# Ordering of the last node block's high-part copy against the first edge-sum blocks on ScalarE

A Trainium2 kernel in Tile, reviewed for correctness before it was run.

## The reference

~~~python
import numpy as np
import jax
import jax.numpy as jnp
def _softmax(x, axis=-1):
    return jax.nn.softmax(x, axis=axis)
def _gelu(x):
    return jax.nn.gelu(x, approximate=True)
def _silu(x):
    return jax.nn.silu(x)
def _sigmoid(x):
    return jax.nn.sigmoid(x)
def _layernorm(x, axis=-1, eps=1e-5):
    m = jnp.mean(x, axis=axis, keepdims=True)
    v = jnp.var(x, axis=axis, keepdims=True)
    return (x - m) / jnp.sqrt(v + eps)
def _scatter_add(tgt, idx, src, axis=0):
    return tgt.at[idx].add(src)
def _segment_sum(src, seg, n):
    return jax.ops.segment_sum(src, seg, n)
kernel_name = 'mk_adj_preln_d2_adj_1024_ccf1ec'
def setup_inputs(seed: int = 0):
    np.random.seed(seed)
    _w = jnp.asarray
    def _rec_inputs():
        import jax
        import jax.numpy as jnp
        _gk = jax.random.key(seed)
        x = 0.5 + 0.2887 * jax.random.normal(jax.random.fold_in(_gk, 1), (3327, 1024), jnp.float32)
        _a = jax.random.bernoulli(jax.random.fold_in(_gk, 2), 0.00480914, (3327, 3327))
        _a = jnp.logical_or(_a, jnp.swapaxes(_a, -1, -2))
        _a = jnp.logical_or(_a, jnp.eye(3327, dtype=bool))
        _af = _a.astype(jnp.float32)
        _af = _af * jax.random.uniform(jax.random.fold_in(_gk, 3), (3327, 3327), jnp.float32, 0.05, 1)
        adj = _af
        return x, adj
    x, adj = _rec_inputs()
    def _L0_gnn_setup():
        import jax, jax.numpy as jnp
        import numpy as np
        NBITS = 4
        N_NODES = 8192
        IN_F = 1024
        OUT_F = 1024
        def _act_quant(x, alpha, b):
            n = float(2 ** b - 1)
            xd = x / alpha
            xc = jnp.minimum(xd, 1.0)
            xq = jnp.round(xc * n) / n
            return xq * alpha
        def _weight_quant(w, alpha, b):
            n = float(2 ** b - 1)
            wd = w / alpha
            wc = jnp.clip(wd, -1.0, 1.0)
            wq = jnp.round(jnp.abs(wc) * n) / n * jnp.sign(wc)
            return wq * alpha
        key = jax.random.key(seed)
        k1, k2, k3 = jax.random.split(key, 3)
        stdv = 1.0 / np.sqrt(OUT_F)
        inp = {'input': jax.random.uniform(k1, (N_NODES, IN_F), dtype=jnp.float32), 'adj': jax.random.uniform(k2, (N_NODES, N_NODES), dtype=jnp.float32), 'adj_scaling_factor': jnp.float32(2.0), 'weight': jax.random.uniform(k3, (IN_F, OUT_F), minval=-stdv, maxval=stdv, dtype=jnp.float32), 'wgt_alpha': jnp.float32(3.0), 'act_alpha': jnp.float32(1.0), 'act_alpha2': jnp.float32(1.0)}
        return inp
    _L0_gnn_all = _L0_gnn_setup()
    _L0_gnn_in = {k: v for k, v in _L0_gnn_all.items() if k in ('adj_scaling_factor', 'weight', 'wgt_alpha', 'act_alpha', 'act_alpha2', )}
    del _L0_gnn_all
    def _L1_gnn_setup():
        import jax, jax.numpy as jnp
        import numpy as np
        ALPHA = 0.2
        NEG = -9000000000000000.0
        N, NFEAT, NHID, NHEADS = (4096, 1024, 64, 8)
        EMB = NHID * NHEADS
        key = jax.random.key(seed)
        ks = jax.random.split(key, 16)
        x = jax.random.normal(ks[0], (N, NFEAT), dtype=jnp.float32)
        adj = (jax.random.uniform(ks[1], (N, N)) < 0.01).astype(jnp.float32)
        adj = jnp.maximum(adj, jnp.eye(N, dtype=jnp.float32))
        s = 0.05
        W = jax.random.normal(ks[2], (NHEADS, NFEAT, NHID), dtype=jnp.float32) * s
        a1 = jax.random.normal(ks[3], (NHEADS, NHID), dtype=jnp.float32) * s
        a2 = jax.random.normal(ks[4], (NHEADS, NHID), dtype=jnp.float32) * s
        W1 = jax.random.normal(ks[5], (EMB // 2, EMB), dtype=jnp.float32) * s
        b1 = jnp.zeros((EMB // 2,), dtype=jnp.float32)
        W2 = jax.random.normal(ks[6], (NFEAT // 4, EMB // 2), dtype=jnp.float32) * s
        b2 = jnp.zeros((NFEAT // 4,), dtype=jnp.float32)
        W3 = jax.random.normal(ks[7], (NFEAT // 2, NFEAT // 4), dtype=jnp.float32) * s
        b3 = jnp.zeros((NFEAT // 2,), dtype=jnp.float32)
        W4 = jax.random.normal(ks[8], (NFEAT, NFEAT // 2), dtype=jnp.float32) * s
        b4 = jnp.zeros((NFEAT,), dtype=jnp.float32)
        return {'x': x, 'adj': adj, 'W': W, 'a1': a1, 'a2': a2, 'W1': W1, 'b1': b1, 'W2': W2, 'b2': b2, 'W3': W3, 'b3': b3, 'W4': W4, 'b4': b4}
    _L1_gnn_all = _L1_gnn_setup()
    _L1_gnn_in = {k: v for k, v in _L1_gnn_all.items() if k in ('W', 'a1', 'a2', 'W1', 'b1', 'W2', 'b2', 'W3', 'b3', 'W4', 'b4', )}
    del _L1_gnn_all
    return {
        "x": x,
        "adj": adj,
        "L0_gnn_adj_scaling_factor": _L0_gnn_in["adj_scaling_factor"],
        "L0_gnn_weight": _L0_gnn_in["weight"],
        "L0_gnn_wgt_alpha": _L0_gnn_in["wgt_alpha"],
        "L0_gnn_act_alpha": _L0_gnn_in["act_alpha"],
        "L0_gnn_act_alpha2": _L0_gnn_in["act_alpha2"],
        "L1_gnn_W": _L1_gnn_in["W"],
        "L1_gnn_a1": _L1_gnn_in["a1"],
        "L1_gnn_a2": _L1_gnn_in["a2"],
        "L1_gnn_W1": _L1_gnn_in["W1"],
        "L1_gnn_b1": _L1_gnn_in["b1"],
        "L1_gnn_W2": _L1_gnn_in["W2"],
        "L1_gnn_b2": _L1_gnn_in["b2"],
        "L1_gnn_W3": _L1_gnn_in["W3"],
        "L1_gnn_b3": _L1_gnn_in["b3"],
        "L1_gnn_W4": _L1_gnn_in["W4"],
        "L1_gnn_b4": _L1_gnn_in["b4"],
    }
def reference(x, adj, L0_gnn_adj_scaling_factor, L0_gnn_weight, L0_gnn_wgt_alpha, L0_gnn_act_alpha, L0_gnn_act_alpha2, L1_gnn_W, L1_gnn_a1, L1_gnn_a2, L1_gnn_W1, L1_gnn_b1, L1_gnn_W2, L1_gnn_b2, L1_gnn_W3, L1_gnn_b3, L1_gnn_W4, L1_gnn_b4):
    import jax
    import jax.numpy as jnp
    def _L0_gnn_ref(input, adj, adj_scaling_factor, weight, wgt_alpha, act_alpha, act_alpha2):
        import jax, jax.numpy as jnp
        import numpy as np
        NBITS = 4
        N_NODES = 8192
        IN_F = 1024
        OUT_F = 1024
        def _act_quant(x, alpha, b):
            n = float(2 ** b - 1)
            xd = x / alpha
            xc = jnp.minimum(xd, 1.0)
            xq = jnp.round(xc * n) / n
            return xq * alpha
        def _weight_quant(w, alpha, b):
            n = float(2 ** b - 1)
            wd = w / alpha
            wc = jnp.clip(wd, -1.0, 1.0)
            wq = jnp.round(jnp.abs(wc) * n) / n * jnp.sign(wc)
            return wq * alpha
        bit = NBITS
        wb = bit - 1
        mean = jax.lax.stop_gradient(jnp.mean(weight))
        std = jax.lax.stop_gradient(jnp.std(weight, ddof=1))
        w_norm = (weight - mean) / std
        weight_q = _weight_quant(w_norm, wgt_alpha, wb)
        x = _act_quant(input, act_alpha, bit)
        wgt_delta = wgt_alpha / (2 ** (bit - 1) - 1)
        act_delta = act_alpha / (2 ** bit - 1)
        support = jnp.matmul(x / act_delta, weight_q / wgt_delta)
        support = support * act_delta * wgt_delta
        support = jax.nn.relu(support)
        support_q = _act_quant(support, act_alpha2, bit)
        support_delta = act_alpha2 / (2 ** bit - 1)
        output = jnp.matmul(adj / adj_scaling_factor, support_q / support_delta)
        return output * adj_scaling_factor * support_delta
    def _L1_gnn_ref(x, adj, W, a1, a2, W1, b1, W2, b2, W3, b3, W4, b4):
        import jax, jax.numpy as jnp
        import numpy as np
        ALPHA = 0.2
        NEG = -9000000000000000.0
        N, NFEAT, NHID, NHEADS = (4096, 1024, 64, 8)
        EMB = NHID * NHEADS
        Wh = jnp.einsum('nf,hfd->hnd', x, W)
        e_src = jnp.einsum('hnd,hd->hn', Wh, a1)
        e_dst = jnp.einsum('hnd,hd->hn', Wh, a2)
        e = jax.nn.leaky_relu(e_src[:, :, None] + e_dst[:, None, :], ALPHA)
        e = jnp.where(adj[None] > 0, e, NEG)
        att = jax.nn.softmax(e, axis=-1)
        h = jnp.einsum('hnm,hmd->hnd', att, Wh)
        h = jax.nn.elu(h)
        enc = jnp.transpose(h, (1, 0, 2)).reshape(x.shape[0], -1)
        out = jax.nn.relu(enc @ W1.T + b1)
        out = jax.nn.relu(out @ W2.T + b2)
        out = jax.nn.relu(out @ W3.T + b3)
        out = out @ W4.T + b4
        return out
    h = jnp.maximum(_layernorm(x, axis=-1), 0.0)
    x = x + _L0_gnn_ref(h, adj, L0_gnn_adj_scaling_factor, L0_gnn_weight, L0_gnn_wgt_alpha, L0_gnn_act_alpha, L0_gnn_act_alpha2)
    h = jnp.maximum(_layernorm(x, axis=-1), 0.0)
    x = x + _L1_gnn_ref(h, adj, L1_gnn_W, L1_gnn_a1, L1_gnn_a2, L1_gnn_W1, L1_gnn_b1, L1_gnn_W2, L1_gnn_b2, L1_gnn_W3, L1_gnn_b3, L1_gnn_W4, L1_gnn_b4)
    return x
~~~

## The kernel before

This version deadlocked:

~~~text
DeadlockException: Deadlock detected!
Tile mf_7139 (needed by I-7140, InstTensorCopy from kernel.py::739) is waiting for a slot of tag 'mf' (without tag= or offset=, a tile's tag is its name) of pool 'mf0' (bufs=1); all of that tag's slots are held by mf_7071.
Tile mps_7070 (needed by I-7073, InstMatmult from kernel.py::743) is waiting for a slot of tag 'mps' (without tag= or offset=, a tile's tag is its name) of pool 's3_m' (bufs=1); all of that tag's slots are held by mps_7010.
Tile sel_7148 (needed by I-7149, InstTensorScalarPtr from kernel.py::933) is waiting for a slot of tag 'sel' (without tag= or offset=, a tile's tag is its name) of pool 'sel' (bufs=4); all of that tag's slots are held by sel_7082, sel_7099, sel_7114, sel_7129.
Tile srow_7333 (needed by I-7334, InstDMACopy from kernel.py::694) is waiting for a slot of tag 'srow' (without tag= or offset=, a tile's tag is its name) of pool 'srow0' (bufs=1); all of that tag's slots are held by srow_6899.
Tile srow_7782 (needed by I-7783, InstDMACopy from kernel.py::694) is waiting for a slot of tag 'srow' (without tag= or offset=, a tile's tag is its name) of pool 'srow1' (bufs=1); all of that tag's slots are held by srow_6928.
If the tiles on a line above must be live at the same time, raise bufs= for their tag or give some of them another tag.
  line 1099, in kernel: with tile.TileContext(nc) as tc:
~~~

Parts that the change does not touch are left out, as marked.

~~~python
from contextlib import ExitStack, nullcontext
import concourse.bass as bass
import concourse.tile as tile
from concourse import mybir
from concourse._compat import with_exitstack
from concourse.masks import make_identity
F32 = mybir.dt.float32
BF16 = mybir.dt.bfloat16
F32R = mybir.dt.float32r
U8 = mybir.dt.uint8
U16 = mybir.dt.uint16
I8 = mybir.dt.int8
AF = mybir.ActivationFunctionType
ALU = mybir.AluOpType
AX = mybir.AxisListType
PSUM = bass.MemoryType.PSUM
DRAM = bass.MemoryType.DRAM
P = 128
N = 3327
T = (N + P - 1) // P
NP = T * P
TH = T // 2
F = 1024
KF = F // P
FC = F // 512
NH = 8
HD = 64
EMB = NH * HD
HC = HD + 1
HW = 4 * HC
NPAIR = NH // 2
D1, D2, D3 = 256, 256, 512
EPS = 1e-5
SLOPE = 0.2
ROUND = 12582912.0
QA = 15.0
QW = 7.0
SUBS = [range(0, 7), range(7, 13), range(13, 20), range(20, 26)]
PARTS = SUBS
BATCHES = {12: 0, T - 3: 13}
GT = 2
# ... lines 42 to 71 left out
):
    nc = tc.nc
    const = ctx.enter_context(tc.tile_pool(name="const", bufs=1))
    dram = ctx.enter_context(tc.tile_pool(name="dram", bufs=1, space=DRAM))
    small = ctx.enter_context(tc.tile_pool(name="small", bufs=4))
    ident = const.tile([P, P], F32, name="ident")
    make_identity(nc, ident)
    ident_b = const.tile([P, P], BF16, name="ident_b")
    nc.vector.tensor_copy(ident_b, ident)
    x1_d = dram.tile([NP, F], F32, name="x1_d")
    mask_d = dram.tile([T, P, T, P], U8, name="mask_d")
    feat_d = dram.tile([T, NH, P, HW], F32, name="feat_d")
    dsum_d = dram.tile([T, NPAIR, P, HW], F32, name="dsum_d")
    src_d = [dram.tile([NH, len(sub) * P], F32, name=f"src_d{i}") for i, sub in enumerate(SUBS)]
    enc_d = dram.tile([2, NP, EMB], U16, name="enc_d")
    const.tile([P, 112], F32, name="gap")
    ndst = const.tile([P, T, NH], F32, name="ndst")
    srcs = const.tile([P, T, NH], F32, name="srcs")
    ratio = const.tile([P, T, NH], F32, name="ratio")
    def reciprocal(t, name):
        r = const.tile([P, 1], F32, name=name)
        tc.keep_in_program_order(nc.vector.reciprocal(r, t))
        return r
    def scaled(t, c, name):
        r = const.tile([P, 1], F32, name=name)
# ... lines 97 to 103 left out
    def half_inverse(v, tag, pin=lambda ins: ins):
        s, r, q = (small.tile([P, 1], F32, tag=tag + c, name=tag + c) for c in "srq")
# ... lines 106 to 110 left out
    def normalised(dst, src):
        stats = small.tile([P, FC, 6], F32, tag="stats", name="stats")
        for c in range(FC):
            nc.vector.bn_stats(stats[:, c, :], src[:, c * 512 : (c + 1) * 512])
        mv = small.tile([P, 2], F32, tag="mv", name="mv")
        nc.vector.bn_aggr(mv, stats.rearrange("p c s -> p (c s)"))
        ins = nc.vector.tensor_scalar(dst, src, mv[:, 0:1], 0.0, ALU.subtract, ALU.max)
        v = small.tile([P, 1], F32, tag="lnv", name="lnv")
        nc.vector.tensor_scalar(v, mv[:, 1:2], EPS, None, ALU.add)
        return ins, v
    def queue_behind(ins, other):
        tc.add_manual_dep(
            ins.ins,
            other.ins.name,
            mybir.DependencyInfo(mybir.DependencyClass.NoSync, mybir.DependencyReason.DATA),
            reason="queue_behind",
        )
    def halves_of_words(words):
        return words.bitcast(U16).rearrange("p (n two) -> p two n", two=2)
    def large(stack, name, shape, dtype=F32):
        pool = tc.tile_pool(name=name, bufs=1, side="right", reuse_waits="tile")
        return stack.enter_context(pool).tile(shape, dtype, name=name)
    with tc.tile_pool(name="at", bufs=2, reuse_waits="tile") as atp:
        turned = None
        def adjacency(t, js, mk, turned):
            nj = len(js)
            r = slice(js[0], js[0] + nj)
            at = atp.tile([P, 7, P], F32, tag="at", name="at", bufs=3)[:, :nj]
            if mk is None:
                mk = atp.tile([P, T, P], U8, tag="mk", name="mk")
# ... lines 141 to 144 left out
            hi = atp.tile([P, 7, P], F32R, tag="hi", name="hi")[:, :nj]
# ... lines 146 to 148 left out
            lo = atp.tile([P, 7, P], F32R, tag="lo", name="lo")[:, :nj]
# ... lines 150 to 167 left out
        with tc.tile_pool(name="s1", bufs=2, reuse_waits="tile") as s1, tc.tile_pool(
            name="s1_mm", bufs=3, space=PSUM, reuse_waits="tile"
        ) as mm_ps, tc.tile_pool(name="s1_tp", bufs=2, space=PSUM, reuse_waits="tile") as tp_ps:
            ones = s1.tile([P, P], F32, name="ones", bufs=1)
            nc.gpsimd.memset(ones, 1.0)
            nth = s1.tile([P, P], F32, name="nth", bufs=1)
            nc.gpsimd.memset(nth, 1.0 / P)
            w_int = s1.tile([P, KF, F], BF16, name="w_int", bufs=1)
            w_stats = s1.tile([P, 2 + 4 * (KF - 2), 3], F32, name="w_stats", bufs=1)
            def pin(ins):
                tc.keep_in_program_order(ins)
            def small_ps(name):
                return mm_ps.tile([P, F], F32, tag="mm", name=name)
            row = const.tile([1, 4], F32, name="row")
# ... lines 182 to 184 left out
            def load(t0):
                xs = s1.tile([P, GT, F], F32, name="xs", bufs=3)
# ... lines 187 to 194 left out
            def half_stats(t, c):
                if c == 0:
                    stats[t] = s1.tile([P, FC, 6], F32, name="stats1", bufs=4)
                pin(nc.vector.bn_stats(stats[t][:, c, :], rows[t][:, c * 512 : (c + 1) * 512]))
            def aggregate(t):
                if t // GT not in mvs:
                    mvs[t // GT] = s1.tile([P, GT, 2], F32, name="mv", bufs=3)
# ... lines 202 to 207 left out
            def measure_on_scalar(mean, squares, src, name):
                junk = s1.tile([P, F], BF16, tag="xq", name="junk", bufs=3)
                total, nmean = (s1.tile([P, 1], F32, name=name + c, bufs=1) for c in "tm")
# ... lines 211 to 214 left out
                junk = s1.tile([P, F], BF16, tag="xq", name="junk", bufs=3)
                pin(nc.scalar.activation(junk, src, AF.Square, bias=nmean, accum_out=squares))
                yield
            def normaliser(p, engine=nc.gpsimd):
                v, s, r, q, nb = (
                    small.tile([P, GT], F32, tag=f"l0{c}", name=f"l0{c}") for c in "vsrqb"
# ... lines 221 to 242 left out
            def to_bytes(t):
                rs, nb = ready.pop(t)
                xbs[t] = s1.tile([P, F], U8, name="xb")
# ... lines 246 to 248 left out
            def quantise(t, engine=nc.vector):
                xq = xqs[t] = s1.tile([P, F], BF16, name="xq", bufs=3)
                pin(engine.tensor_scalar(xq, xbs.pop(t), QA, None, ALU.min))
                xqts[t] = s1.tile([P, KF, P], BF16, name="xqt", bufs=4)
                if not by_tensor(t):
                    nc.sync.dma_start_transpose(xqts[t], xqs.pop(t))
            def transpose(t):
                tps[t] = tp_ps.tile([P, KF, P], BF16, name="tp")
# ... lines 257 to 261 left out
            def product(t, c, k):
                if c == 0 and k == 0:
                    mms[t] = mm_ps.tile([P, F], F32, tag="mm", name="mm")
# ... lines 265 to 276 left out
            def support_bytes(t):
                sbs[t] = s1.tile([P, F], U8, tag="sb", name="sb", bufs=3)
# ... lines 279 to 289 left out
            BY_ACT = (0, 3)
# ... lines 291 to 301 left out
            def scale_and_bias(r, mean, factor, tag):
                b = small.tile([P, 1], F32, name=tag + "b", bufs=1)
# ... lines 304 to 308 left out
            every = const.tile([P, 4], F32, name="every")
# ... lines 310 to 314 left out
            to_q = const.tile([P, 1], F32, name="to_q")
# ... lines 316 to 331 left out
            to_s = const.tile([P, 1], F32, name="to_s")
# ... lines 333 to 340 left out
            w_mv = small.tile([P, 2], F32, name="w_mv")
# ... lines 342 to 345 left out
            dev = small.tile([P, 1], F32, name="w_dev")
# ... lines 347 to 350 left out
            mean = small.tile([P, 1], F32, name="w_mean")
            pin(nc.vector.tensor_copy(mean, ps[:, 0:1]))
            half_stats(1, 1)
            mvs[0] = s1.tile([P, GT, 2], F32, name="mv", bufs=3)
            aggregate(1)
            unbiased = F * F / (F * F - 1.0)
            sw, rw, qw, var = (small.tile([P, 1], F32, name=f"w{c}", bufs=1) for c in "srqv")
            pin(nc.scalar.activation(sw, ps2[:, 0:1], AF.Sqrt, scale=unbiased))
            pin(nc.vector.tensor_scalar(var, ps2[:, 0:1], unbiased, None, ALU.mult))
            v1, s1_, r1, q1 = (small.tile([P, 1], F32, name=f"x1{c}", bufs=1) for c in "vsrq")
# ... lines 361 to 368 left out
            def round_weight(c, k, engine=nc.scalar):
                r = slice(c * 512, (c + 1) * 512)
                wb = wbs[c, k] = s1.tile([P, 512], I8, name="wb", bufs=8)
# ... lines 372 to 378 left out
            def first(i):
                if i == 0:
                    pin(nc.vector.reciprocal(r1, s1_))
                elif i == 1:
                    pin(nc.vector.scalar_tensor_tensor(q1, v1, r1, s1_, ALU.mult, ALU.add))
                elif i == 2:
                    pin(nc.vector.reciprocal(r1, q1))
                else:
# ... lines 387 to 396 left out
            ORDER = """
# ... lines 398 to 427 left out
            V = nc.vector
            supp = ExitStack()
            s_int = []
            for step in ORDER:
# ... lines 432 to 434 left out
                if op == "round":
                    round_weight(*at, V if by_v else nc.scalar)
                elif op == "clamp":
                    clamp_weight(*at, V if by_v else nc.gpsimd)
                elif op == "product":
                    for k in range(at[2], at[3] + 1):
                        product(*at[:2], k)
                elif op == "support":
                    if not s_int:
                        w_life.close()
# ... lines 445 to 485 left out
        with tc.tile_pool(name="wh", bufs=1, reuse_waits="tile") as whp, tc.tile_pool(
            name="s2", bufs=2, reuse_waits="tile"
        ) as s2, tc.tile_pool(name="mm", bufs=2, space=PSUM, reuse_waits="tile") as mm_ps, tc.tile_pool(
            name="s2_wh", bufs=2, space=PSUM, reuse_waits="tile"
        ) as wh_ps, tc.tile_pool(name="s2_sp", bufs=1, space=PSUM, reuse_waits="tile") as sp_ps, tc.tile_pool(
            name="s2_last", bufs=1, space=PSUM, reuse_waits="tile"
        ) as last_ps:
            whead = whp.tile([P, KF, EMB], F32, name="whead")
            a1_t = whp.tile([P, EMB], F32, name="a1_t")
            a2_t = whp.tile([P, EMB], F32, name="a2_t")
            def transposed_by_dma(y):
                ht = s2.tile([P, KF, P], F32, name="ht", bufs=1)
                parts = []
                for c in range(FC):
                    yh = s2.tile([P, 2, 512], U16, name="yh", bufs=2)
                    nc.scalar.copy(yh, halves_of_words(y[:, c * 512 : (c + 1) * 512]))
                    yht = s2.tile([P, KF, P], U16, name="yht", bufs=2)
                    last = nc.sync.dma_start_transpose(yht, yh.rearrange("p two f -> p (two f)"))
                    parts.append(yht)
                for c, yht in enumerate(parts):
# ... lines 506 to 510 left out
                    )
                return ht, last
            def transposed_by_tensor(y):
                ht = s2.tile([P, KF, P], F32, name="ht", bufs=1)
                ends, copies = [], []
                for g in range(KF // 4):
                    tp = last_ps.tile([P, 4, P], F32, tag="last", name="tp2")
# ... lines 518 to 524 left out
            def heads(t, ht, r, own=None):
                if t == T - 1:
                    whm = last_ps.tile([P, EMB], F32, tag="last", name="whm")
                else:
                    whm = wh_ps.tile([P, EMB], F32, name="whm")
# ... lines 530 to 537 left out
                wht = s2.tile([P, EMB], F32, name="wht", bufs=1)
# ... lines 539 to 542 left out
                dst = small.tile([P, NH], F32, name="dst")
                for a_t, e in ((a1_t, src), (a2_t, dst)):
                    prod = s2.tile([P, EMB], F32, name="prod", bufs=1)
# ... lines 546 to 551 left out
                if t in BATCHES:
                    sp = sp_ps.tile([P, EMB], F32, name="sp")
# ... lines 554 to 558 left out
                    srct = s2.tile([P, P], F32, name="srct")
# ... lines 560 to 566 left out
                ft = s2.tile([P, NH, 2, HC], F32, name="ft", bufs=1)
# ... lines 568 to 573 left out
                fw = s2.tile([P, NH, 2, 2 * HC], F32R, name="fw", bufs=1)
                f2 = ft.rearrange("p h q c -> p h (q c)")
                if own is not None:
                    parts = [dst[:, t].rearrange("p (q c) -> p q c", q=2) for dst in own]
                    ups = parts[0][:, 0], parts[1][:, 0].rearrange("p (e c) -> p e c", e=2)
                    downs = parts[0][:, 1], parts[1][:, 1].rearrange("p (e c) -> p e c", e=2)
                    values = f2[:, 0], ft[:, :2, 1]
                    for up, value in zip(ups, values):
                        own_ups.append(nc.scalar.copy(up, value))
                    for up, down, value in zip(ups, downs, values):
                        own_lows.append(nc.vector.tensor_tensor(down, value, up.bitcast(F32), ALU.subtract))
                highs = nc.scalar.copy(fw[:, :, 0], f2)
                lows = nc.vector.tensor_tensor(fw[:, :, 1], f2, fw[:, :, 0].bitcast(F32), ALU.subtract)
                dw = s2.tile([P, NPAIR, 2, 2, HC], F32R, name="dw", bufs=1)
                for q in range(2):
                    nc.scalar.copy(
                        dw[:, :, q],
                        fw[:, :, q, HC:].bitcast(F32).rearrange("p (g e) c -> p g e c", e=2),
                    )
                nc.gpsimd.dma_start(
                    feat_d[t].rearrange("h p c -> p h c"),
                    fw.bitcast(F32).rearrange("p h q c -> p h (q c)"),
                )
                nc.gpsimd.dma_start(
                    dsum_d[t].rearrange("g p c -> p g c"),
                    dw.bitcast(F32).rearrange("p g q e c -> p g (q e c)"),
                )
                return of_k, products, lows, powers, scaled, own_lows, own_ups, highs, taken
            before = None
            for t in range(T):
                xt = s2.tile([P, F], F32, name="xt2")
                with tc.issue_after(turned.ins) if turned is not None else nullcontext():
                    load_rows(xt, x, t)
                mm = mm_ps.tile([P, F], F32, tag="mm", name="mm2")
                for js in PARTS:
                    hi, lo = part
                    part = next(columns, None)
                    if js is PARTS[-1] and before is not None and t < T - 1:
                        heads(*before)
                    for q, j in enumerate(js):
                        for which in (hi, lo):
                            for c in range(FC):
                                nc.tensor.matmul(
                                    mm[:, c * 512 : (c + 1) * 512],
                                    which[:, q, :],
                                    s_int[j][:, c * 512 : (c + 1) * 512],
                                    start=(j == 0 and which is hi),
                                    stop=(j == T - 1 and which is lo),
                                )
                if t == 0:
                    for dst, ap in (
                        (whead, w_heads.rearrange("(k p) e -> p k e", p=P)),
                        (a1_t, a1.partition_broadcast(P)),
                        (a2_t, a2.partition_broadcast(P)),
                    ):
                        tc.keep_in_program_order(nc.sync.dma_start(dst, ap))
                y = s2.tile([P, F], F32, name="y", bufs=1)
                nc.scalar.activation(y, mm, AF.Copy, scale=r_asf)
                resumed = nc.vector.tensor_scalar(y, y, asf_t, sup_delta, ALU.mult, ALU.mult)
                nc.vector.tensor_tensor(xt, xt, y, ALU.add)
                nc.gpsimd.dma_start(x1_d[t * P : (t + 1) * P, :], xt)
                _, v = normalised(y, xt)
                r = half_inverse(v, "ln")
                lacking = nc.vector.tensor_scalar(r, r, 2.0, None, ALU.mult)
                if t == T - 1:
                    break
                ht, turned = transposed_by_dma(y)
                before = t, ht, r
            supp.close()
            wide = ctx.enter_context(ExitStack())
            xs = large(wide, "xs", [P, 7, 2, 2 * HC])
            masks = [None, large(wide, "mask1", [P, 6, T, P], U8)]
            early = ExitStack()
            dw = large(early, "dw", [P, T, HW], F32R)
            f_even = large(early, "f_even", [P, T, HW], F32R)
            masks[0] = large(early, "mask0", [P, 7, T, P], U8)
            of_k, products, lows, powers, scaled, own_lows, _, _, taken = heads(*before, own=(f_even, dw))
            queue_behind(products[0], lacking)
            queue_behind(taken, lacking)
            ht, turns, copies = transposed_by_tensor(y)
            queue_behind(turns[0][0], of_k[-1])
            queue_behind(copies[0], taken)
            queue_behind(powers[0], copies[-1])
            last = heads(T - 1, ht, r, own=(f_even, dw))
            queue_behind(last[1][0], lows)
    halves = [(SUBS[0], SUBS[1]), (SUBS[2], SUBS[3])]
    units = [(c, g) for c in range(2) for g in range(NPAIR)]
    attends = [(c, g, e, si) for c, g in units for e in range(2) for si in range(2)]
    STEPS = 4 * T
    EDGE = 13 * T
    FIRST = 7
    START = T - 2
    YOUNG = 9
    FRONT = 6
    LATE = 62
    LAST = 14
    with tc.tile_pool(name="srow0", bufs=1, reuse_waits="tile") as srow0, tc.tile_pool(
        name="sel", bufs=4, reuse_waits="tile"
    ) as selp, tc.tile_pool(name="mf0", bufs=1, reuse_waits="tile") as mf0, tc.tile_pool(
        name="mf1", bufs=1, reuse_waits="tile"
    ) as mf1, tc.tile_pool(name="srow1", bufs=1, reuse_waits="tile") as srow1, tc.tile_pool(
        name="md", bufs=2, reuse_waits="tile"
    ) as mdp, tc.tile_pool(name="f1", bufs=1, reuse_waits="tile") as f1p, tc.tile_pool(
        name="s3", bufs=1, reuse_waits="tile"
    ) as s3, tc.tile_pool(
        name="s3_acc", bufs=7, space=PSUM, reuse_waits="tile"
    ) as acc_ps, tc.tile_pool(name="s3_m", bufs=1, space=PSUM, reuse_waits="tile") as m_ps:
        f_odd = f1p.tile([P, T, HW], F32R, name="f_odd")
        def load_features(dst, ap, h, pieces):
            for js in pieces:
                r = slice(js[0], js[-1] + 1)
                nc.sync.dma_start(dst[:, r].bitcast(F32), ap[r, h].rearrange("t p c -> p t c"))
        def load_mask(si, sub, js=slice(0, T)):
            for b, t in enumerate(sub):
                ins = nc.sync.dma_start(masks[si][:, b, js], mask_d[t][:, js])
            return ins
        def load_src(i):
            c, g, e, si = attends[i]
            nb = len(halves[c][si])
            srow = (srow1 if i % 2 else srow0).tile([P, 7, P], F32, tag="srow", name="srow")
            ins = nc.sync.dma_start(
                srow[:, :nb].rearrange("p b i -> p (b i)"),
                src_d[2 * c + si][2 * g + e].partition_broadcast(P),
            )
            return srow, ins
        def last_src():
            first = max(BATCHES) + 1
            n = (T - first) * NH
            sp = m_ps.tile([P, 512], F32, tag="mps", name="sp2")
            nc.tensor.transpose(sp[:n, :P], srcs[:, first:].rearrange("p t h -> p (t h)"), ident)
            srct = s3.tile([P, P], F32, name="srct2")
            nc.scalar.copy(srct[:n], sp[:n, :P])
            for u in range(first, T):
                at = u - SUBS[-1][0]
                nc.gpsimd.dma_start(
                    src_d[-1][:, at * P : (at + 1) * P], srct[(u - first) * NH : (u - first + 1) * NH]
                )
        def all_edges():
            for u, (c, g) in enumerate(units):
                blocks = [t for sub in halves[c] for t in sub]
                resident = u == 0 or units[u - 1][0] == c
                md = mdp.tile([P, 13, 2 * HC], F32, tag="md", name="md")
                mds.append(md)
                def mask_of(i):
                    if resident:
                        return masks[0][:, i] if i < 7 else masks[1][:, i - 7]
                    mask = s3.tile([P, T, P], U8, tag="mask1", name="mask1", bufs=2)
                    nc.sync.dma_start(mask, mask_d[blocks[i]])
                    return mask
                upcoming = mask_of(0)
                for i in range(len(blocks)):
                    mask = upcoming
                    if i + 1 < len(blocks):
                        upcoming = mask_of(i + 1)
                    ps = m_ps.tile([P, 512], F32, tag="mps", name="mps")[:, :HW]
                    for j in range(T):
                        if j % TH == 0:
                            mf = (mf1 if j else mf0).tile([P, TH, P], F32R, tag="mf", name="mf")
                            amid = u == i == 0
                            behind = nullcontext()
                            if u == 0 and i * T + j <= T:
                                behind = tc.issue_after((last[6] if i else powers)[-1].ins)
                            elif (u, i) == (0, 1):
                                behind = tc.issue_after(emptied.ins)
                            with behind:
                                ins = nc.scalar.copy(mf, mask[:, j : j + TH, :])
                            if amid:
                                queue_behind(last[-1], ins)
                        summed[:] = [
                            nc.tensor.matmul(ps, mf[:, j % TH, :], dw[:, j, :], start=(j == 0), stop=(j == T - 1))
                        ]
                        if j == T - 1:
                            if i in (0, 7):
                                part = mdp.tile([P, 7, 2, 2 * HC], F32, tag="part", name="part", bufs=1)
                            emptied = nc.scalar.copy(part[:, i % 7], ps.rearrange("p (q c) -> p q c", q=2))
                            if u == i == 0:
                                queue_behind(last[7], emptied)
                            if i in (6, 12):
                                r = slice(i - i % 7, i + 1)
                                n = i % 7 + 1
                                nc.vector.tensor_tensor(md[:, r], part[:, :n, 0], part[:, :n, 1], ALU.add)
                        yield
                    if (u, i) == (0, 4):
                        last_src()
        def edge_steps(n):
            if n < YOUNG:
                return min(max(0, n - FIRST) * START, START)
            if n < LATE:
                return START + (EDGE - START) * (n - YOUNG) // (LATE - YOUNG)
            u = min((n - LATE) // STEPS, len(units) - 2)
            m = n - LATE - STEPS * u
            span = STEPS + (LAST if u == len(units) - 2 else 0)
            first = min(T, max(0, (m - 6) * 2))
            rest = (EDGE - T) * max(0, m - 19) // (span - 19)
            return EDGE * (u + 1) + first + min(rest, EDGE - T)
        mds, summed = [], []
        edges = all_edges()
        done = 0
        def close(i):
            c, g, e, si = attends[i]
            h = 2 * g + e
            sub = halves[c][si]
            nb = len(sub)
            md = mds[i // 4][:, sub[0] - 13 * c : sub[0] - 13 * c + nb, e * HC : (e + 1) * HC]
            sums = EDGE * (i // 4) + (EDGE if si else 7 * T)
            yield 0
            su = s3.tile([P, 7, 2, HC], F32, tag="su", name="su")
            s2d = su.rearrange("p b q c -> p b (q c)")
            pin(nc.vector.tensor_tensor(s2d[:, :nb], xs[:, :nb, 0], xs[:, :nb, 1], ALU.add))
            up, dn = su[:, :nb, 0], su[:, :nb, 1]
            for b, t in enumerate(sub):
                nc.scalar.activation(up[:, b], up[:, b], AF.Copy, scale=ratio[:, t, h : h + 1])
            yield sums
            pin(nc.vector.tensor_tensor(dn, md, dn, ALU.subtract))
            yield 0
            pin(nc.vector.tensor_tensor(up, up, dn, ALU.add))
            yield 0
            rs = small.tile([P, 7, 1], F32, tag="rs", name="rs")
            pin(nc.vector.reciprocal(rs[:, :nb], up[:, :, HD:]))
            ht = s3.tile([P, 7, HD], F32, tag="ht3", name="ht3", bufs=2)
            for b in range(nb):
                nc.scalar.activation(ht[:, b], up[:, b, :HD], AF.Copy, scale=rs[:, b])
            ex = s3.tile([P, 7, HD], F32, tag="ex", name="ex")
            nc.scalar.activation(ex[:, :nb], ht[:, :nb], AF.Relu, scale=-1.0)
            nc.scalar.activation(ex[:, :nb], ex[:, :nb], AF.Exp, scale=-1.0)
            yield 0
            pin(
                nc.vector.scalar_tensor_tensor(
                    ht[:, :nb], ex[:, :nb], -1.0, ht[:, :nb], ALU.add, ALU.max
                )
            )
            eh = s3.tile([P, 7, HD], F32, tag="ex", name="eh").rearrange("p b d -> p (b d)")
            eh = eh.bitcast(U16).rearrange("p (q n) -> p q n", q=2)[:, :, : nb * HD]
            nc.scalar.copy(eh, halves_of_words(ht[:, :nb].rearrange("p b d -> p (b d)")))
            for q in range(2):
                nc.gpsimd.dma_start(
                    enc_d[q, sub[0] * P : (sub[-1] + 1) * P, h * HD : (h + 1) * HD].rearrange(
                        "(b p) d -> p b d", p=P
                    ),
                    eh[:, q].rearrange("p (b d) -> p b d", d=HD),
                )
        def pin(ins):
            tc.keep_in_program_order(ins)
        closing = []
        def close_more():
            if closing and closing[0][1] <= done:
                gen = closing[0][0]
                need = next(gen, None)
                closing[0] = gen, need
                if need is None:
                    closing.pop(0)
        old, young = PARTS[:3], [range(20, 24)]
        ins = load_mask(0, SUBS[0], slice(0, TH))
        with tc.issue_after(ins.ins):
            srow, ins = load_src(0)
        queue_behind(turned, ins)
        with tc.issue_after(turned.ins):
            load_features(f_even, feat_d, 0, old[:1])
            ins = load_mask(0, SUBS[0], slice(TH, T))
        with tc.issue_after(ins.ins):
            load_features(f_even, feat_d, 0, old[1:])
            load_features(dw, dsum_d, 0, old)
            load_features(dw, dsum_d, 0, young)
            load_features(f_even, feat_d, 0, young)
            load_mask(1, SUBS[1])
            load_features(f_odd, feat_d, 1, old + young + [range(T - 2, T - 1), range(T - 1, T)])
        for i, (c, g, e, si) in enumerate(attends):
            if i == len(attends) - 1:
                early.close()
                mlp = ctx.enter_context(ExitStack())
                def nodes(name):
                    n = large(mlp, name, [P, T * HW])
                    return (
                        n[:, : 4 * EMB].bitcast(U16).rearrange("p (q r) -> p q r", q=2),
                        n[:, 4 * EMB : 4 * (EMB + F)].rearrange("p (q e) -> p q e", q=4),
                    )
                weights = large(mlp, "weights", [P, T * HW])
                enc_x1 = [nodes("nodes0")]
                rest = large(mlp, "rest", [P, 7 * NP // 4])
                bb4 = rest[:, :F]
                bb1, bb2, bb3 = (rest[:, F + 4 * q : F + 4 * q + 4] for q in range(3))
                h1_0 = rest[:, F + 16 : F + 16 + D1 // P * 512].rearrange("p (m c) -> p m c", c=512)
                enct0 = rest[:, 2 * F + 16 : 2 * F + 16 + EMB // P * 512].rearrange(
                    "p (k c) -> p k c", c=512
                )
                w_at = iter((0, EMB * D1 // P, (EMB * D1 + D1 * D2) // P, (EMB * D1 + D1 * D2 + D2 * D3) // P))
                def weight(ap, k, m):
                    at = next(w_at)
                    wt = weights[:, at : at + k * m].rearrange("p (k m) -> p k m", k=k)
                    nc.sync.dma_start(wt, ap.rearrange("(k p) m -> p k m", p=P))
                    return wt
                def by_feature(enc, cols):
                    k = EMB // P
                    return enc[:, :, : k * cols].rearrange("p q (k c) -> p q k c", k=k)
                def load_encoded(i, tiles):
                    rows = slice(tiles[0] * P, (tiles[-1] + 1) * P)
                    for q in range(2):
                        nc.sync.dma_start_transpose(
                            by_feature(enc_x1[i][0], rows.stop - rows.start)[:, q], enc_d[q, rows]
                        )
                def load_x1(i, tiles):
                    for q, t in enumerate(tiles):
                        nc.sync.dma_start(enc_x1[i][1][:, q, :], x1_d[t * P : (t + 1) * P, :])
                load_encoded(0, range(0, 4))
                load_x1(0, range(0, 4))
                w1 = weight(w1t, EMB // P, D1)
                with nc.allow_non_contiguous_dma(reason="biases of a few hundred elements"):
                    for bb, ap in ((bb1, b1), (bb2, b2), (bb3, b3)):
                        m = ap.shape[0] // P
                        nc.sync.dma_start(bb[:, :m], ap.rearrange("(m p) -> p m", p=P))
                w2, w3 = weight(w2t, D1 // P, D2), weight(w3t, D2 // P, D3)
                w4 = weight(w4t, D3 // P, F)
                nc.sync.dma_start(bb4, b4.partition_broadcast(P))
                def first_layer():
                    for k in range(EMB // P):
                        with tc.issue_after(freed.ins) if k > 1 else nullcontext():
                            nc.scalar.copy(
                                halves_of_words(enct0[:, k]), by_feature(enc_x1[0][0], 512)[:, :, k]
                            )
                        yield
                    for m in range(D1 // P):
                        ps = m_ps.tile([P, 512], F32, tag="mps", name="h0_ps")
                        for k in range(EMB // P):
                            nc.tensor.matmul(
                                ps,
                                w1[:, k, m * P : (m + 1) * P],
                                enct0[:, k],
                                start=(k == 0),
                                stop=(k == EMB // P - 1),
                            )
                            if k == EMB // P - 1:
                                nc.scalar.activation(
                                    h1_0[:, m], ps, AF.Relu, bias=bb1[:, m : m + 1]
                                )
                            yield
                first_group = first_layer()
            h = 2 * g + e
            sub, mask = halves[c][si], masks[si]
            nb = len(sub)
            f = f_odd if e else f_even
            srow_next = load_src(i + 1)[0] if i + 1 < len(attends) else None
            accs = [acc_ps.tile([P, HW], F32, tag="acc", name="acc") for _ in sub]
            for j in range(T):
# ... lines 917 to 927 left out
                sel = selp.tile([P, 7, P], F32R, tag="sel", name="sel")
                behind = nullcontext()
                if i == 0 and j >= 4:
                    behind = tc.issue_after((scaled if j < 8 else last[4]).ins)
                with behind:
                    ins = nc.vector.scalar_tensor_tensor(
# ... lines 934 to 940 left out
                if i == 0 and j < 4:
                    queue_behind(resumed, ins)
                elif i == 0 and j == 7:
                    for later in (*own_lows, lows):
                        queue_behind(later, ins)
                elif i == 0 and j == 9:
                    for later in last[5]:
                        queue_behind(later, ins)
                elif i == 0 and j == 14:
                    queue_behind(last[2], ins)
                behind = nullcontext()
                if i == 0 and j < 18:
                    behind = tc.issue_after(
                        (turns[0][1], *[turns[1][1]] * 3, *[last[0][-1]] * 4, *summed * 10)[j].ins
                    )
                with behind:
# ... lines 957 to 960 left out
                if i == 0 and j in (0, 3):
                    queue_behind(turns[1][0] if j == 0 else last[0][0], ins)
                while done < edge_steps(n + 1):
                    next(edges)
# ... lines 965 to 979 left out
    with tc.tile_pool(name="s4", bufs=2, reuse_waits="tile") as s4, tc.tile_pool(
        name="s4_ps", bufs=4, space=PSUM, reuse_waits="tile"
    ) as ps_p, tc.tile_pool(name="s4_o", bufs=2, space=PSUM, reuse_waits="tile") as o_ps:
        enc_x1.append(nodes("nodes1"))
        groups = [range(t0, min(t0 + 4, T)) for t0 in range(0, T, 4)]
        def dense(xt, wt, bt, cols, tag, by_input=False):
            k_n, m_n = wt.shape[1], wt.shape[2] // P
            yt = s4.tile([P, m_n, 512], F32, tag=tag, name=tag)
            order = [(k, m) for m in range(m_n) for k in range(k_n)]
            pss = {}
            for k, m in sorted(order) if by_input else order:
                if k == 0:
                    pss[m] = ps_p.tile([P, 512], F32, tag="ps", name=f"{tag}_ps")
# ... lines 993 to 1006 left out
        def joined(g):
            load_encoded(g % 2, groups[g])
            xt = s4.tile([P, EMB // P, 512], F32, name="enct")
# ... lines 1010 to 1013 left out
        def rows_out(t, x1, h3, q, halfway=lambda: None):
            nc.vector.tensor_tensor(x1[:, q, :], x1[:, q, :], bb4, ALU.add)
            yo = s4.tile([P, F], F32, name="yo")
# ... lines 1017 to 1021 left out
            whole = None if by_halves else o_ps.tile([P, F], F32, name="o")
            for c in range(FC):
                cs = slice(c * 512, (c + 1) * 512)
                ps = ps_p.tile([P, 512], F32, tag="ps", name="o_half") if by_halves else whole[:, cs]
# ... lines 1026 to 1042 left out
        for g, tiles in enumerate(groups):
# ... lines 1044 to 1051 left out
            for q, t in enumerate(tiles):
                def next_layer():
                    nonlocal h
                    if following[q] is not None:
                        wt, bt, tag = following[q]
                        h = dense(h, wt, bt, len(groups[g + 1]) * P, tag)
                last = q == len(tiles) - 1
                rows_out(t, enc_x1[g % 2][1], h3, q, *([next_layer] if last else []))
                if not last:
                    next_layer()
            h3 = h
def kernel(**inputs):
# ... lines 1064 to 1091 left out
    for name, v in given.items():
        v = np.ascontiguousarray(v)
        arrays[f"in_{name}"] = v
        args.append(
            nc.dram_tensor(f"in_{name}", v.shape, mybir.dt.from_np(v.dtype), kind="ExternalInput").ap()
        )
    args.append(nc.dram_tensor("out_0", (N, F), F32, kind="ExternalOutput").ap())
# ... lines 1099 to 1102 left out
~~~

## The change

The kernel overlaps the end of the first GNN layer with the start of the attention layer by placing the last `heads` call's instructions among the first `sel`, `mf` and matmul steps through NoSync edges. The previous version queued the last `highs` copy behind `emptied`, the evacuation of the first edge-sum block from PSUM. This version queues it behind the ScalarE copy that fills `mf` for the second block at `j == 0`. `highs` then still follows the urgent mask copies but no longer waits for the evacuation.

~~~diff
--- before.py
+++ after.py
@@ -738,17 +738,17 @@
                             with behind:
                                 ins = nc.scalar.copy(mf, mask[:, j : j + TH, :])
                             if amid:
                                 queue_behind(last[-1], ins)
+                            elif (u, i, j) == (0, 1, 0):
+                                queue_behind(last[7], ins)
                         summed[:] = [
                             nc.tensor.matmul(ps, mf[:, j % TH, :], dw[:, j, :], start=(j == 0), stop=(j == T - 1))
                         ]
                         if j == T - 1:
                             if i in (0, 7):
                                 part = mdp.tile([P, 7, 2, 2 * HC], F32, tag="part", name="part", bufs=1)
                             emptied = nc.scalar.copy(part[:, i % 7], ps.rearrange("p (q c) -> p q c", q=2))
-                            if u == i == 0:
-                                queue_behind(last[7], emptied)
                             if i in (6, 12):
                                 r = slice(i - i % 7, i + 1)
                                 n = i % 7 + 1
                                 nc.vector.tensor_tensor(md[:, r], part[:, :n, 0], part[:, :n, 1], ALU.add)
~~~

## The check

The check is the build for the chip, then a run in the instruction-level simulator with its race detector on. The run must end, and the outputs must be finite and agree with the reference within bounds. The ways it can end:

A. it passes
B. a data race: two accesses to the same memory (SBUF, PSUM or DRAM) that nothing orders, a PSUM bank conflict among them
C. a semaphore race: a wait that different increments can meet, or an increment or clear that is not ordered with a wait and can change what the wait sees
D. deadlock or hang: instructions wait on each other for ever, whether the build finds the cycle, the simulator stops, or the run times out
E. NaN or inf turns up in an output or on the way
F. wrong values: finite, but they differ from the reference by more than the check allows
G. a read of memory that was never written or still holds another tile's data, or an access out of bounds
H. the build refuses the kernel: no space, an operand or instruction that the hardware rules do not allow, or a check of the builder such as low-precision accumulation
I. the chip stops the program with an error

## The review, before the run

**Where the old build stood.** Tile numbers fix the state.
- Each attention step takes 9 ids: `sel`, its write and 7 matmuls.
- `mps_7010` is edge block 0 and `mps_7070` is block 1. Sixty ids apart leaves room for 33 block-0 ids and exactly three attention steps, j = 8, 9, 10.
- `sel_7082`, `7099`, `7114` and `7129` are therefore j = 11 to 14, and `sel_7148` is j = 15.

Sel j = 14 had its slot, so attention j = 10 had been scheduled. That step is issued after `summed`, which was then block 0's last matmul. Every block-0 matmul was therefore scheduled, and `mps_7010` was held only for `emptied`.

**What held `emptied`.** Its PSUM input was complete, so what remains is its destination, `part`. That tile is in a pool laid over the closed `wh`/`s2` pools with `reuse_waits="tile"`, so its first write waits for earlier tiles to be released. Of the edges that make old work wait on new work, these were already met:
- `taken` behind the block-0 `mf` copies;
- the first `own_lows` and `lows` behind sel 7;
- the last `own_lows` behind sel 9;
- the last `lows` behind sel 14.

Only `queue_behind(last[7], emptied)` was open. The ring was `emptied` → old s2 storage → `lows` and DMA stores → `highs` → `emptied`. Which s2 tile lies under `part` cannot be read off, because some lines are omitted; this step is by elimination.

**Does the new edge close another ring?** `queue_behind(last[7], ins)` at `(0, 1, 0)` waits for the copy into `mf_7071`. The old report shows that tile already holding the mf0 slot, so the copy is reachable without `highs`. It needs:
- block 0's matmuls 0 to 12, to free mf0;
- `last[6][-1]`, the last `own_ups`, which comes before `highs` and does not read `fw`;
- `mask0`, which is loaded.

None of these reads `fw`. After `highs`, `lows` needs sel 14, which needs attention 10, which needs block-0 matmul 25, which needs the last `own_lows` behind sel 9. All were reachable before. Then the `dw` copies and the two stores finish, s2 is released, `emptied` runs, `mps_7070` gets its bank, and attention 11 onward is freed. The waits on mf block 2, sel 15 and both `srow` tiles were consequences of the same stop.

**Branch structure.** `amid` is false for i = 1, so the `elif` is reached. j = 0 satisfies `j % TH == 0`, so `ins` is the new copy. It fires once, for u = 0 only. Both instructions are on ScalarE, so a NoSync edge suffices.

**mf1 of block 1.** It stays under `tc.issue_after(emptied.ins)`; `emptied` is block 0's and is bound by then.

**PSUM.** `acc` takes 7 banks and `mps` one, 8 in all. Block 1's start matmul waits for the slot, hence for `emptied`. The Trainium skill's PSUM page says a start matmul clears written-bits over its whole bank; only one group is live in that bank.

**Data.** `highs` still precedes `lows`, the `dw` copies and the stores of `feat_d[25]` and `dsum_d[25]` through real tile dependencies. In the first unit, columns 24 and 25 of `f_even` and `dw` come from `own_ups`/`own_lows`, not from `fw`. `f_odd` reads `feat_d[25]` in its own piece, and attention first uses it at i = 2.

**Numerics, shapes, space.** No operand, dtype, tile or pool changes. Only the order of independent work moves.

**Least trusted place.** The storage wait of `part` on s2. If it also hung on something other than the last `highs` chain, the build would stop again at the same spot. No such edge is visible.

A 84%, B 2%, C 1%, D 8%, E 1%, F 2%, G 1%, H 1%, I 0%.

Forecast: A.

## The result

The version passed the check.

## Why

The two builds differ only in the edge on `last[7]`, the last `highs` copy. The old build deadlocked and this one passed, so `queue_behind(last[7], emptied)` was a necessary part of the old ring. What has to be explained is why the replacement edge closes no other ring.

**State of the old build.** In code order the last `highs` comes first, then block 0's `mps` and `emptied`, then block 1's `mps` and `mf`.
- The ids `mps_7070`, `mf_7071` and matmul I-7073 are consecutive steps of one block start. Its predecessor `mps_7010` lies 60 ids earlier.
- Block 0 takes 33 ids: one `mps`, two `mf`, two copies, 26 matmuls, `part` and `emptied`. The other 27 are three attention steps of 9 each (j = 8, 9, 10).
- That makes `sel_7082` to `sel_7129` j = 11 to 14, and `sel_7148` j = 15.

`sel_7129` held a slot, so attention j = 10 had been scheduled. That step is issued after `summed`, by then block 0's last matmul. So every matmul of block 0 had been scheduled, and `mps_7010` was kept only by `emptied`. The later tile `mps_7070` waited for the earlier `mps_7010` to be released. The waits on `mf_7139`, `sel_7148` and the `srow` tiles follow from that stop.

**Why the new target is safe.** `mf_7071` already held its slot in the old report, and a tile gets its slot at its first write. So the copy that `queue_behind(last[7], ins)` now names was reached in a build where `highs`, queued behind the stuck `emptied`, was not. The code agrees: the copy needs `mf0` freed by block 0's matmuls 0 to 12, and `last[6][-1]`, an `own_ups` copy that does not read `fw`.

**What follows `highs`.** `lows` is queued behind sel j = 14, which the old report also shows as reached. Then the `dw` copies and the stores to `feat_d` and `dsum_d` can run, and the storage of `s2` can be released.

**Results.** No operand or tile changes. `highs`, `lows` and the stores stay ordered by their data. In the first unit `f_even` and `dw` get their last two columns from `own_ups` and `own_lows`, not from `fw`. PSUM is full at 7 + 1 banks, and block 1's start matmul still waits for `emptied` through the `mps` slot.

**Slips that would bring the ring back (not run).**
- At `(0, 1, 13)` the copy is issued after `emptied` by `tc.issue_after(emptied.ins)`, so `highs` would again sit behind `emptied`.
- At block 2's first copy, `mf_7139` needs block 1's matmuls to free `mf_7071`. Those need the bank that `emptied` releases.

**Not settled.** How `emptied` depended on `highs` is not printed. Its only other need is `part`, and the likely path is storage shared with the closed `s2` pool. That is elimination: the report lists no wait on `part`, and the address map is not shown. No timing is shown either, so whether the move helps speed is open.

## On a chip

The pass says nothing about speed on a chip, and no timing is shown. The Trainium skill's PSUM page says that two engines touching the same bank in the same 32-partition quadrant at once are not arbitrated: an error is raised and the data can be wrong, so the chip depends on the ordering of the block's last matmul, `emptied` and the next start matmul that the race detector accepted. Nothing shown suggests that the change weakens it.

## The review in hindsight

The forecast was right. The deciding step was reading the old report as a list of what had been reached: "The old report shows that tile already holding the mf0 slot, so the copy is reachable without `highs`." That showed the new edge's target to be reachable before `highs` without knowing where any tile lies in memory. The second useful step was the count of 33 ids plus three attention steps, which fixed which `sel` tiles were held. It showed that block 0's matmuls were complete and left only `emptied`.

The path from `emptied` back to the storage of `s2` was given as elimination and named as the least trusted place. That was fair, and the pass does not reveal the path. The review could have added that `(0, 1, 13)` would put `highs` behind `emptied` again (not run), since it cites the edge on the `mf1` copy.

## What to carry to other kernels

When an ordering edge is moved to break a deadlock, look in the old report for proof that the new target had already been scheduled while the delayed instruction had not; here `mf_7071` holding its slot is such proof for its first write, a copy that writes only that tile. Then follow what the delayed instruction releases, and check that none of it is needed on the way to the target. Neighbouring copies in one loop are not alike: check which of them carry their own edge behind the stuck instruction or need the slot it frees.
